# A change to a kernel

A Trainium2 kernel in raw Bass. Each change is traced through the code before it is run; then its result is given, and at the end why.

## The inputs

From the reference program:

~~~python
kernel_name = 'mk_gnn_resnorm_d2_gnn_r32_2d070c'
~~~

The reference program's inputs, by name, type and shape:

~~~text
x: float32 [3125, 64]
src: int32 [53125]
dst: int32 [53125]
edge_attr_3: float32 [53125, 3]
edge_attr_64: float32 [53125, 64]
L0_gnn_W: float32 [8, 64, 64]
L0_gnn_root: float32 [64, 64]
L0_gnn_gamma: float32 [64]
L0_gnn_beta: float32 [64]
L1_gnn_W1: float32 [64, 128]
L1_gnn_b1: float32 [128]
L1_gnn_W2: float32 [128, 64]
L1_gnn_b2: float32 [64]
L1_gnn_bn_gamma: float32 [64]
L1_gnn_bn_beta: float32 [64]
~~~

## The kernel

This version passes the check below. Parts that the changes do not touch are left out, as marked.

~~~python
from contextlib import ExitStack
import concourse.bass as bass
from concourse import mybir
F32 = mybir.dt.float32
I32 = mybir.dt.int32
I16 = mybir.dt.int16
U8 = mybir.dt.uint8
F8 = mybir.dt.float8e4
BF16 = mybir.dt.bfloat16
ALU = mybir.AluOpType
ACT = mybir.ActivationFunctionType
AX = mybir.AxisListType
def gnn_two_layers(nc, x, src, dst, ea3, ea64, wk_d, root_d, gamma0, beta0,
                   w1_d, b1_d, w2_d, b2_d, gamma1, beta1, out):
    P = 128
    N, C = x.shape
    E = src.shape[0]
    NK = wk_d.shape[0]
    HID = w1_d.shape[1]
    D = ea3.shape[1]
    SLOTS = 4
    CH = 8
    T = -(-E // (P * CH * SLOTS)) * CH * SLOTS
    NCH = T // CH
    AHEAD = SLOTS
    STEP = 2
    IDXS = STEP * CH
    GATHERED = CH * 16
    WIN = 12
    KIN = NK + 1
    ZW = KIN * WIN
    RW = CH * WIN
    NR = -(-(N + WIN) // RW)
    NPAD = NR * RW
    PN = 125
    NT = N // PN
    TPB = 7
    NB = -(-NT // TPB)
    NQ = -(-NT // 4)
    FULL = E // P
    REST = E - FULL * P
    BLK = -(-T // P)
    LASTROWS = FULL - (BLK - 1) * P
    TB = T - (BLK - 1) * P
    GROUP = 2
    GWIN = 20
    PAIRS = NT * GWIN
    G = T // GROUP
    GPC = CH // GROUP
    NA = -(-(N + GWIN) // 4) * 4
    MB = 4
    AB = 4 * PN
    NAB = -(-N // AB)
    SPLIT = 3
    HIGH_BITS = -0x0F0F0F10
    COUNT_SCALE = 512.0
    NOWHERE = -8192.0
    MAGIC = 12582912.0
    EPS = 1e-5
    assert N == PN * NT and NB <= 4 and BLK == 4 and D == 3 and NK == 8 and NAB == 7
    assert 0 <= LASTROWS < TB and P == 2 * C and HID == P and FULL == T - 1 and GPC == MB
    ctx = ExitStack()
    with ctx:
        def sb(name, shape, dt=F32):
            return ctx.enter_context(nc.sbuf_tensor(name, shape, dt))
        def sem(name):
            return ctx.enter_context(nc.semaphore(name))
        adj = sb("adj", [P, NT, NA], U8)
        src_col = sb("src_col", [P, T + AHEAD * CH], I32)
        idx = sb("idx", [P, AHEAD * CH], I32)
        dst_col = sb("dst_col", [P, T])
        rel = sb("rel", [P, T + STEP * CH])
        comb = sb("comb", [P, T + STEP * CH])
        srcp = sb("srcp", [P, T + STEP * CH])
        missed_row = sb("missed_row", [P, 1])
        missed_any = sb("missed_any", [1, 2], I32)
        base_f = sb("base_f", [1, T + 1])
        base = sb("base", [1, T], I32)
        turn = sb("turn", [1, G], I32)
        basis = sb("basis", [P, T + STEP * CH, KIN])
        place = adj[:, :, :].rearrange("p t w -> p (t w)").bitcast(F32)
        sizes = [BLK * P * D, BLK * P, BLK * P, D * T * 2, T * 4, T, T, T, T, T, T,
                 BLK * P, BLK * P, N]
        ends = [sum(sizes[:n + 1]) for n in range(len(sizes))]
        lead = NT * NA // 4 - ends[-1]
        (ea3_rows, src_rows_f, dst_rows_f, w_lohi, w_pair, real, missed, missed2, srcf, srcj, steps_bad,
         src_rows, dst_rows, xt) = (
            place[:, lead + e - n:lead + e] for n, e in zip(sizes, ends))
        ea3_rows = ea3_rows.rearrange("p (b e d) -> p b e d", b=BLK, e=P)
        src_rows_f = src_rows_f.rearrange("p (b e) -> p b e", b=BLK)
        dst_rows_f = dst_rows_f.rearrange("p (b e) -> p b e", b=BLK)
        src_rows = src_rows.bitcast(I32).rearrange("p (b e) -> p b e", b=BLK)
        dst_rows = dst_rows.bitcast(I32).rearrange("p (b e) -> p b e", b=BLK)
        w_lohi = w_lohi.rearrange("p (d t s) -> p d t s", d=D, s=2)
        w_pair = w_pair.rearrange("p (t s) -> p t s", s=4)
        whot = sb("whot", [P, 2, CH, ZW])
        ohp = sb("ohp", [P, 2, CH, PN], BF16)
        pair = sb("pair", [P, 2, CH, PAIRS], BF16)
        rows = sb("rows", [P, SLOTS, CH, P])
        z_sb = sb("z_sb", [P, 2, CH, KIN, WIN])
        agg = sb("agg", [P, 2, NPAD])
        x_nm = sb("x_nm", [PN, NT, C])
        u = sb("u", [P, N])
        xt = xt[0:C, :]
        hid = rows[:, :, :, :].rearrange("p s t c -> p (s t c)")[:, 0:N]
        xroot = u[0:PN, 0:NT * C].rearrange("p (t c) -> p t c", c=C)
        ident = sb("ident", [P, P])
        ones = sb("ones", [P, P])
        iota_i = pair[:, 0, 0:2, :].rearrange("p t w -> p (t w)").bitcast(I32)
        iota_h = sb("iota_h", [P, PAIRS], I16)
        iota_f = sb("iota_f", [P, PN])
        hot = sb("hot", [P, CH, WIN])
        wk = sb("wk", [C, NK, C])
        root = sb("root", [C, C])
        w1 = sb("w1", [P, HID])
        w2 = sb("w2", [HID, C])
        b1 = sb("b1", [HID, 1])
        vecs = sb("vecs", [PN, 5, C])
        h = pair[0:PN, :, :, :].rearrange("p s t w -> p (s t w)").bitcast(F32)[:, 0:NT * C].rearrange(
            "p (t c) -> p t c", c=C)
        sq = whot[0:PN, :, :, :].rearrange("p s t w -> p (s t w)")[:, 0:NT * C].rearrange("p (t c) -> p t c", c=C)
        x1 = z_sb[0:PN, :, :, :, :].rearrange("p b t k w -> p (b t k w)")[:, 0:NT * C].rearrange(
            "p (t c) -> p t c", c=C)
        res = xroot
        bank_sums = pair[0:PN, :, :, :].rearrange("p s t w -> p (s t w)").bitcast(F32)[
            :, NT * C:NT * C + 2 * NB * C].rearrange("p (n b c) -> p n b c", n=2, b=NB)
        inv_cnt = sb("inv_cnt", [PN, NT])
        mean = sb("mean", [PN, C])
        var = sb("var", [PN, C])
        std = sb("std", [PN, C])
        scale = sb("scale", [PN, C])
        ln_sum = sb("ln_sum", [PN, NT])
        ln_mean = sb("ln_mean", [PN, NT])
        ln_var = sb("ln_var", [PN, NT])
        ln_std = sb("ln_std", [PN, NT])
        ln_rstd = sb("ln_rstd", [PN, NT])
        over = h.rearrange("p t c -> p (t c)").bitcast(I32)[:, 0:NA // 4]
        over_f = sq.rearrange("p t c -> p (t c)")[:, 0:NA // 4]
        over_row = sb("over_row", [PN, 1])
        fb_idx = sb("fb_idx", [P, 1], I32)
        fb_rel = sb("fb_rel", [P, 2])
        fb_hot = sb("fb_hot", [P, RW])
        fb_whot = rows[:, 1, :, :].rearrange("p t c -> p (t c)")[:, 0:CH * ZW].rearrange(
            "p (t k w) -> p t k w", k=KIN, w=WIN)
        table = basis[0:PN, :, :].rearrange("p t k -> p (t k)").bitcast(BF16)[:, 0:NT * SPLIT * C].rearrange(
            "p (t c) -> p t c", c=SPLIT * C)
        x1_dram = nc.dram_tensor("x1_scratch", (N, C), F32).ap()
        ps = ctx.enter_context(nc.psum_tensor("ps", [P, 8, 512], F32))
        z_ps, t_ps, m_ps = ps[:, 0:2, :], ps[:, 2:4, :], ps[:, 4:4 + MB, :]
        pads_set = sem("pads_set")
        src_loaded, dst_loaded, ea3_loaded = sem("src_loaded"), sem("dst_loaded"), sem("ea3_loaded")
        x_loaded, weights_loaded, vecs_loaded = sem("x_loaded"), sem("weights_loaded"), sem("vecs_loaded")
        pool_step = sem("pool_step")
        ident_ready, iota_ready, ones_ready = sem("ident_ready"), sem("iota_ready"), sem("ones_ready")
        src_f_ready, dst_f_ready = sem("src_f_ready"), sem("dst_f_ready")
        src_turned, dst_turned, ea3_turned = sem("src_turned"), sem("dst_turned"), sem("ea3_turned")
        src_col_ready, dst_col_ready, basis_in = sem("src_col_ready"), sem("dst_col_ready"), sem("basis_in")
        base_ready = sem("base_ready")
        base_spread, missed_ready, missed_summed, flag_ready = (
            sem("base_spread"), sem("missed_ready"), sem("missed_summed"), sem("flag_ready"))
        over_ready, over_summed, over_flag_ready = sem("over_ready"), sem("over_summed"), sem("over_flag_ready")
        xt_turned, xt_ready, xroot_done, xroot_ready = (
            sem("xt_turned"), sem("xt_ready"), sem("xroot_done"), sem("xroot_ready"))
        idx_ready = sem("idx_ready")
        begun = sem("begun")
        gathered = [sem(f"gathered{s}") for s in range(SLOTS)]
        ea_loaded = [sem(f"ea_loaded{s}") for s in range(SLOTS)]
        ea_rest_loaded = sem("ea_rest_loaded")
        hot_ready, whot_ready, oh_ready = sem("hot_ready"), sem("whot_ready"), sem("oh_ready")
        whot_used = sem("whot_used")
        z_done, zsb_ready = sem("z_done"), sem("zsb_ready")
        t_ready, added = sem("t_ready"), sem("added")
        m_ready = sem("m_ready")
        agg_done, adj_kept = sem("agg_done"), sem("adj_kept")
        fb_ea, fb_z, fb_zsb, fb_done = sem("fb_ea"), sem("fb_z"), sem("fb_zsb"), sem("fb_done")
        fb_fetched = [sem("fb0_fetched"), sem("fb1_fetched")]
        fb_idx_ready = [sem("fb0_idx_ready"), sem("fb1_idx_ready")]
        fb_w, fb_t = [sem("fb0_w"), sem("fb1_w")], [sem("fb0_t"), sem("fb1_t")]
        fb_step, fb_added = [sem("fb0_step"), sem("fb1_step")], [sem("fb0_added"), sem("fb1_added")]
        turned0, counts_turned = sem("turned0"), sem("counts_turned")
        counts_read, half_kept, halves_added = sem("counts_read"), sem("half_kept"), sem("halves_added")
        h_ready = [sem("h0_ready"), sem("h1_ready")]
        h_summed = [sem("h0_summed"), sem("h1_summed")]
        sq_summed = [sem("sq0_summed"), sem("sq1_summed")]
        sums_ready = [sem("sums0_ready"), sem("sums1_ready")]
        centred = [sem("centred0"), sem("centred1")]
        squared = [sem("squared0"), sem("squared1")]
        vars_ready = [sem("vars0_ready"), sem("vars1_ready")]
        var_ready = [sem("var0_ready"), sem("var1_ready")]
        std_ready = [sem("std0_ready"), sem("std1_ready")]
        y_ready, exp_ready = sem("y_ready"), sem("exp_ready")
        ln_centred = [sem("ln_centred0"), sem("ln_centred1")]
        ln_squared = [sem("ln_squared0"), sem("ln_squared1")]
        ln_var_ready = [sem("ln_var0_ready"), sem("ln_var1_ready")]
        ln_std_ready = [sem("ln_std0_ready"), sem("ln_std1_ready")]
        x1_ready, x1_stored, out_ready, out_stored = (
            sem("x1_ready"), sem("x1_stored"), sem("out_ready"), sem("out_stored"))
        table_ready, adj_summed = sem("table_ready"), sem("adj_summed")
        u_act_ready, u_dve_ready = sem("u_act_ready"), sem("u_dve_ready")
        hid_ps_ready, hid_ready, h1_ps_ready = sem("hid_ps_ready"), sem("hid_ready"), sem("h1_ps_ready")
        dve_step = sem("dve_step")
        block = ctx.enter_context(nc.Block())
        def upper_halves(a):
            lead = [slice(None)] * (len(a.shape) - 1)
            return a.bitcast(BF16)[(*lead, slice(1, None, 2))]
        def node_major(a):
            return a.rearrange("(t p) c -> p t c", p=PN)
        def quad_tiles(b):
            return range(4 * b, min(4 * b + 4, NT))
        def halves_of(b):
            ts = quad_tiles(b)
            bank, at = (b, 0) if b < NQ - 1 else (7, P)
            return ps[0:PN, bank, at:at + len(ts) * P].rearrange("p (t a c) -> p t a c", a=2, c=C)
        def bank_tiles(b):
            return range(b * TPB, min((b + 1) * TPB, NT))
        ea64_full = ea64[0:FULL * P, :].rearrange("(t p) c -> p t c", p=P)
        adj8 = adj[:, :, :].bitcast(F8)
        @block.sync
        def _(sp):
            sp.wait_ge(pads_set, 3)
            def load_rows(tile, d, loaded, per):
                lead = (BLK - 1) * P * P
                view = d if per == 1 else d.rearrange("e d -> (e d)")
                sp.dma_start(tile[:, 0:BLK - 1], view[0:lead * per].rearrange(
                    "(b r k) -> r b k", b=BLK - 1, r=P)).then_inc(loaded, 16)
                sp.dma_start(tile[0:LASTROWS, BLK - 1], view[lead * per:FULL * P * per].rearrange(
                    "(r k) -> r k", r=LASTROWS)).then_inc(loaded, 16)
                sp.dma_start(tile[LASTROWS:LASTROWS + 1, BLK - 1, 0:REST * per],
                             view[FULL * P * per:E * per].rearrange("(r k) -> r k", r=1)).then_inc(loaded, 16)
            load_rows(src_rows, src, src_loaded, 1)
            load_rows(dst_rows, dst, dst_loaded, 1)
            load_rows(ea3_rows[:, :, :, :].rearrange("p b e d -> p b (e d)"), ea3, ea3_loaded, D)
            sp.dma_start(x_nm[:, :, :], node_major(x)).then_inc(x_loaded, 16)
            sp.dma_start(root[:, :], root_d).then_inc(weights_loaded, 16)
            sp.dma_start(wk[:, :, :], wk_d.rearrange("k i o -> i k o")).then_inc(weights_loaded, 16)
            sp.dma_start(w1[0:C, :], w1_d).then_inc(weights_loaded, 16)
            sp.dma_start(w1[C:P, :], w1_d).then_inc(weights_loaded, 16)
            sp.dma_start(w2[:, :], w2_d).then_inc(weights_loaded, 16)
            sp.dma_start(b1[:, :], b1_d.rearrange("(p a) -> p a", a=1)).then_inc(weights_loaded, 16)
            for n, v in enumerate((gamma0, beta0, b2_d, gamma1, beta1)):
                sp.dma_start(vecs[:, n, :], v.rearrange("(a c) -> a c", a=1).to_broadcast([PN, C])
                             ).then_inc(vecs_loaded, 16)
            def load_ea(c, s):
                sp.wait_ge(z_done, c * 2 + 2)
                sp.dma_start(rows[:, s, :, C:P], ea64_full[:, bass.ds(c * CH, CH), :]).then_inc(ea_loaded[s], 16)
            with sp.Fori(0, NCH // SLOTS - 1) as i:
                for s in range(SLOTS):
                    load_ea(i * SLOTS + s, s)
            for s in range(SLOTS - 1):
                load_ea(NCH - SLOTS + s, s)
            sp.wait_ge(z_done, NCH * 2)
            sp.dma_start(rows[0:REST, SLOTS - 1, CH - 1, C:P], ea64[FULL * P:E, :]).then_inc(ea_rest_loaded, 16)
            sp.wait_ge(ea_rest_loaded, 16)
            sp.dma_start(rows[:, SLOTS - 1, 0:CH - 1, C:P], ea64_full[:, FULL - CH + 1:FULL, :]).then_inc(
                ea_loaded[SLOTS - 1], 16)
            sp.wait_ge(flag_ready, 1)
            flag = sp.value_load(missed_any[0:1, 0:1], min_val=0, max_val=1 << 30)
            with sp.If(flag > 0):
                sp.wait_ge(agg_done, 1)
                with sp.Fori(0, FULL) as t:
                    sp.wait_ge(fb_added[0], t * NR + 1)
                    sp.dma_start(rows[:, 0, 0, C:P], ea64[bass.ds(t * P, P), :]).then_inc(fb_ea, 16)
                sp.wait_ge(fb_added[0], FULL * NR + 1)
                sp.dma_start(rows[0:REST, 0, 0, C:P], ea64[FULL * P:E, :]).then_inc(fb_ea, 16)
            for b in range(NB):
                ts = bank_tiles(b)
                sp.wait_ge(out_ready, b + 1)
                sp.dma_start(node_major(out)[:, ts[0]:ts[-1] + 1, :],
                             res[:, ts[0]:ts[-1] + 1, :]).then_inc(out_stored, 16)
            sp.wait_ge(out_stored, 16 * NB)
        @block.gpsimd
        def _(pool):
            nc.gpsimd.memset(ident[:, :], 0.0).then_inc(pool_step, 1)
            nc.gpsimd.iota(iota_i[:, :], pattern=[[1, PAIRS]], base=0, channel_multiplier=0).then_inc(iota_ready, 1)
            pool.wait_ge(pool_step, 1)
            nc.gpsimd.affine_select(out=ident[:, :], in_=ident[:, :], compare_op=ALU.not_equal, fill=1.0,
                                    base=0, pattern=[[-1, P]], channel_multiplier=1).then_inc(ident_ready, 1)
            with nc.Fori(0, NCH // SLOTS, engines=[pool.engine], head_slot={pool.engine: 0}) as i:
                for s in range(SLOTS):
                    c = i * SLOTS + s
                    if s % STEP == 0:
                        pool.wait_ge(idx_ready, i * (SLOTS // STEP) + (s // STEP + 1))
                    pool.wait_ge(z_done, c * 2 + 2)
                    pool.sem_inc(begun, 1)
                    for t in range(CH):
                        pool.indirect_dma_start(
                            rows[:, s, t, 0:C], None, x,
                            bass.IndirectOffsetOnAxis(ap=idx[:, s * CH + t:s * CH + t + 1], axis=0)).then_inc(gathered[s], 16)
            def gather_again(of, layer):
                with pool.Fori(0, T) as t:
                    pool.wait_ge(fb_idx_ready[layer], t + 1)
                    pool.wait_ge(fb_added[layer], t * NR + 1)
                    pool.sem_inc(begun, 1)
                    pool.indirect_dma_start(
                        rows[:, 0, 0, 0:C], None, of,
                        bass.IndirectOffsetOnAxis(ap=fb_idx[:, 0:1], axis=0)).then_inc(fb_fetched[layer], 16)
            pool.wait_ge(flag_ready, 1)
            flag = pool.value_load(missed_any[0:1, 0:1], min_val=0, max_val=1 << 30)
            with pool.If(flag > 0):
                pool.wait_ge(agg_done, 1)
                gather_again(x, 0)
            pool.wait_ge(over_flag_ready, 1)
            flag1 = pool.value_load(missed_any[0:1, 1:2], min_val=0, max_val=1 << 30)
            with pool.If(flag1 > 0):
                pool.wait_ge(x1_stored, 16)
                gather_again(x1_dram, 1)
        @block.tensor
        def _(pe):
            pe.wait_ge(ident_ready, 1)
            def turn_rows(dstp, rows_of, turned):
                for b in range(BLK):
                    n = P if b < BLK - 1 else TB
                    last = nc.tensor.transpose(dstp[:, b * P:b * P + n], rows_of(b)[0:n, :], ident[0:n, 0:n])
                last.then_inc(turned, 1)
            pe.wait_ge(src_f_ready, 1)
            turn_rows(ps[:, 4, :], lambda b: src_rows_f[:, b, :], src_turned)
            pe.wait_ge(dst_f_ready, 1)
            turn_rows(ps[:, 5, :], lambda b: dst_rows_f[:, b, :], dst_turned)
            pe.wait_ge(ones_ready, 1)
            pe.wait_ge(src_col_ready, 1)
            pe.wait_ge(base_ready, 1)
            nc.tensor.matmul(ps[:, 6, 0:T], ones[0:1, :], base_f[0:1, 0:T], start=True, stop=True)
            nc.tensor.matmul(ps[:, 4, 0:T], ones[0:1, :], base_f[0:1, 1:T + 1],
                             start=True, stop=True).then_inc(base_spread, 1)
            pe.wait_ge(ea3_loaded, 48)
            for d in range(D):
                turn_rows(ps[:, (0, 1, 7)[d], :], lambda b: ea3_rows[:, b, :, d], ea3_turned)
            pe.wait_ge(missed_ready, 1)
            nc.tensor.matmul(ps[0:1, 5, 0:1], missed_row[:, 0:1], ones[:, 0:1],
                             start=True, stop=True).then_inc(missed_summed, 1)
            pe.wait_ge(x_loaded, 16)
            for g in range(-(-NT // 4)):
                if g >= 2:
                    pe.wait_ge(xt_ready, g - 1)
                for j in range(4 * g, min(4 * g + 4, NT)):
                    last = nc.tensor.transpose(t_ps[0:C, g % 2, (j % 4) * PN:(j % 4 + 1) * PN],
                                               x_nm[:, j, :], ident[0:PN, 0:PN])
                last.then_inc(xt_turned, 1)
            pe.wait_ge(xt_ready, -(-NT // 4))
            pe.wait_ge(basis_in, 1)
            pe.wait_ge(weights_loaded, 96)
            for b in range(NB):
                for j in bank_tiles(b):
                    last = nc.tensor.matmul(ps[0:PN, b, (j % TPB) * C:(j % TPB + 1) * C],
                                            xt[:, j * PN:(j + 1) * PN], root[:, :], start=True, stop=True)
            last.then_inc(xroot_done, 1)
            pe.wait_ge(xroot_ready, 1)
            pe.wait_ge(flag_ready, 1)
            def count_pairs(c, g, n, par=0):
                t = g * GROUP + n
                if n == 0:
                    if t % (CH // 2) == 0:
                        pe.wait_ge(oh_ready, c * 2 + (t // (CH // 2) + 1))
                    pe.wait_ge(adj_kept, c * GPC + (g + 1))
                return nc.tensor.matmul(m_ps[0:PN, g, 0:PAIRS], ohp[:, par, t, :], pair[:, par, t, :],
                                        start=(n == 0), stop=(n == GROUP - 1), skip_group_check=True)
            def carry_over(c, g, par):
                t = g * GROUP + GROUP - 1
                at = pe.value_load(bass.AP(turn, offset=c * GPC + g, ap=[[G, 1], [1, 1]]))
                nc.tensor.matmul(
                    m_ps[0:PN, (g + 1) % MB, 0:PAIRS].rearrange("p (j w) -> p j w", w=GWIN)[:, :, 0],
                    ohp[:, par, t, :],
                    bass.AP(pair, offset=at + (par * CH + t) * PAIRS, ap=[[2 * CH * PAIRS, P], [GWIN, NT]]),
                    start=False, stop=True, skip_group_check=True).then_inc(m_ready, 1)
            def sum_ea(par, z_of):
                nc.tensor.matmul(t_ps[C:P, par, RW:2 * RW], ident[:, C:P], z_of[:, :, NK, :],
                                 start=True, stop=True)
            def through_kernels(par, z_of, ready):
                for k in range(NK):
                    low = C * (k % 2)
                    last = nc.tensor.matmul(t_ps[low:low + C, par, 0:RW], wk[:, k, :], z_of[0:C, :, k, :],
                                            start=(k < 2), stop=(k >= NK - 2))
                last.then_inc(ready, 1)
            def count_edges(par, hot_of):
                return nc.tensor.matmul(t_ps[0:C, par, RW:2 * RW], upper_halves(ones[:, 0:C]),
                                        upper_halves(hot_of)[:, :, NK * WIN:ZW], start=True, stop=True)
            pe.wait_ge(t_ready, 2)
            count_pairs(0, 0, 0)
            count_pairs(0, 0, 1).then_inc(m_ready, 1)
            count_pairs(0, 1, 0)
            count_pairs(0, 1, 1)
            def chunk(i, s, first=False):
                c, par = i * SLOTS + s, s % 2
                prev = 1 - par
                pe.wait_ge(gathered[s], i * GATHERED + GATHERED)
                pe.wait_ge(ea_loaded[s], i * 16 + 16)
                pe.wait_ge(whot_ready, c + 1)
                for t in range(CH):
                    g, n = t // GROUP, t % GROUP
                    if n == 0:
                        carry_over(c, g, par)
                    if g + 2 < GPC:
                        count_pairs(c, g + 2, n, par)
                    else:
                        count_pairs(i * SLOTS + (s + 1), g + 2 - GPC, n, prev)
                    half = t // (CH // 2)
                    if t % (CH // 2) == 0:
                        pe.wait_ge(zsb_ready, c * 2 + (half + 1))
                    at = (t % (CH // 2)) * ZW
                    last = nc.tensor.matmul(z_ps[:, half, at:at + ZW], rows[:, s, t, :], whot[:, par, t, :],
                                            start=True, stop=True)
                    if t % (CH // 2) == CH // 2 - 1:
                        last.then_inc(z_done, 1)
                    if t == CH // 2 - 1 and not first:
                        pe.wait_ge(zsb_ready, c * 2 + 2)
                        sum_ea(prev, z_sb[:, prev, :, :, :])
                        through_kernels(prev, z_sb[:, prev, :, :, :], t_ready)
                pe.wait_ge(added, c * CH + CH)
                count_edges(par, whot[:, par, :, :]).then_inc(whot_used, 1)
            for s in range(SLOTS):
                chunk(0, s, first=(s == 0))
            with pe.Fori(1, NCH // SLOTS) as i:
                for s in range(SLOTS):
                    chunk(i, s)
            pe.wait_ge(zsb_ready, NCH * 2 + 2)
            sum_ea(1, z_sb[:, 1, :, :, :])
            through_kernels(1, z_sb[:, 1, :, :, :], t_ready)
            flag = pe.value_load(missed_any[0:1, 0:1], min_val=0, max_val=1 << 30)
            with pe.If(flag > 0):
                pe.wait_ge(agg_done, 1)
                with pe.Fori(0, T) as t:
                    with pe.Fori(0, NR) as r:
                        n = t * NR + r
                        pe.wait_ge(fb_fetched[0], t * 16 + 16)
                        pe.wait_ge(fb_ea, t * 16 + 16)
                        pe.wait_ge(fb_w[0], n + 1)
                        for half in range(2):
                            last = nc.tensor.matmul(
                                z_ps[:, half, 0:CH // 2 * ZW], rows[:, 0, 0, :],
                                fb_whot[:, half * (CH // 2):(half + 1) * (CH // 2), :, :].rearrange(
                                    "p w k n -> p (w k n)"), start=True, stop=True)
                        last.then_inc(fb_z, 1)
                        pe.wait_ge(fb_zsb, n + 1)
                        count_edges(0, fb_whot[:, :, :, :].rearrange("p w k n -> p w (k n)"))
                        sum_ea(0, z_sb[:, 0, :, :, :])
                        through_kernels(0, z_sb[:, 0, :, :, :], fb_t[0])
            pe.wait_ge(agg_done, 2)
            for b in range(NQ - 1):
                for j in quad_tiles(b):
                    last = nc.tensor.transpose(ps[0:PN, b, (j % 4) * P:(j % 4 + 1) * P],
                                               agg[:, 0, j * PN:(j + 1) * PN], ident[:, :])
                last.then_inc(turned0, 1)
                if b == 1:
                    nc.tensor.transpose(ps[0:PN, 7, P:2 * P], agg[:, 0, (NT - 1) * PN:N], ident[:, :])
                    for j in range(NT):
                        last = nc.tensor.transpose(ps[0:PN, 7, j:j + 1], agg[0:1, 1, j * PN:(j + 1) * PN],
                                                   ident[0:1, 0:1])
                    last.then_inc(counts_turned, 1)
            def batch_sums(layer):
                for n, (wait, ready) in enumerate(((h_summed, sums_ready), (sq_summed, vars_ready))):
                    for b in range(NB):
                        pe.wait_ge(wait[layer], b + 1)
                        last = nc.tensor.matmul(ps[0:PN, 6 + n, 0:C], ones[0:PN, 0:PN], bank_sums[:, n, b, :],
                                                start=(b == 0), stop=(b == NB - 1))
                    last.then_inc(ready[layer], 1)
            batch_sums(0)
            def adj_part(b, j):
                return adj8[0:PN, j, b * AB:min((b + 1) * AB, N)]
            def sum_part(b, low):
                return ps[low:low + C, b, 0:min(AB, N - b * AB)]
            for tb in range(NB):
                pe.wait_ge(table_ready, tb + 1)
                for j in bank_tiles(tb):
                    for b in range(NAB):
                        nc.tensor.matmul(ps[:, b, 0:min(AB, N - b * AB)], table[:, j, 0:P], adj_part(b, j),
                                         start=(j == 0), stop=False, skip_group_check=True)
            pe.wait_ge(over_ready, 1)
            nc.tensor.matmul(ps[0:1, 7, 0:1], missed_row[:, 0:1], ones[:, 0:1], start=True, stop=False)
            nc.tensor.matmul(ps[0:1, 7, 0:1], over_row[:, 0:1], ones[0:PN, 0:1],
                             start=False, stop=True).then_inc(over_summed, 1)
            for b in range(NAB):
                for j in range(NT):
                    last = nc.tensor.matmul(sum_part(b, C * (j % 2)), table[:, j, P:P + C], adj_part(b, j),
                                            start=False, stop=(j >= NT - 2), skip_group_check=True)
                last.then_inc(adj_summed, 1)
            pe.wait_ge(over_flag_ready, 1)
            flag1 = pe.value_load(missed_any[0:1, 1:2], min_val=0, max_val=1 << 30)
            with pe.If(flag1 > 0):
                with pe.Fori(0, T) as t:
                    with pe.Fori(0, NR) as r:
                        n = t * NR + r
                        pe.wait_ge(fb_fetched[1], t * 16 + 16)
                        pe.wait_ge(fb_w[1], n + 1)
                        nc.tensor.matmul(ps[C:P, 7, 0:RW], rows[:, 0, 0, 0:C], fb_hot[:, :],
                                         start=True, stop=True).then_inc(fb_t[1], 1)
            def hid_bank(b):
                return (7, 0)[b % 2]
            for b in range(NAB):
                n = min(AB, N - b * AB)
                pe.wait_ge(u_act_ready, b + 1)
                pe.wait_ge(u_dve_ready, b + 1)
                if b >= 2:
                    pe.wait_ge(hid_ready, b - 1)
                nc.tensor.matmul(ps[:, hid_bank(b), 0:n], w1[:, :], u[:, b * AB:b * AB + n],
                                 start=True, stop=True).then_inc(hid_ps_ready, 1)
            for b in range(NB):
                for j in bank_tiles(b):
                    pe.wait_ge(hid_ready, j // 4 + 1)
                    last = nc.tensor.matmul(ps[0:PN, 1 + b, (j % TPB) * C:(j % TPB + 1) * C],
                                            hid[:, j * PN:(j + 1) * PN], w2[:, :], start=True, stop=True)
                last.then_inc(h1_ps_ready, 1)
            batch_sums(1)
        @block.scalar
        def _(act):
            def lay_out(first, to):
                nc.scalar.copy(bass.AP(idx, offset=to, ap=[[AHEAD * CH, P], [1, IDXS]]),
                               src_col[:, bass.ds(first, IDXS)]).then_inc(idx_ready, 1)
            act.wait_ge(src_col_ready, 1)
            for n in range(AHEAD // STEP):
                lay_out(n * IDXS, n * IDXS)
            for g in range(-(-NT // 4)):
                act.wait_ge(xt_turned, g + 1)
                n = min(4, NT - 4 * g) * PN
                nc.scalar.copy(xt[:, 4 * g * PN:4 * g * PN + n], t_ps[0:C, g % 2, 0:n]).then_inc(xt_ready, 1)
            act.wait_ge(xroot_done, 1)
            for b in range(NB):
                ts = bank_tiles(b)
                last = nc.scalar.copy(xroot[:, ts[0]:ts[-1] + 1, :],
                                      ps[0:PN, b, 0:len(ts) * C].rearrange("p (t c) -> p t c", c=C))
            last.then_inc(xroot_ready, 1)
            act.wait_ge(flag_ready, 1)
            def keep_pairs(c, g):
                start = act.value_load(bass.AP(base, offset=c * CH + g * GROUP, ap=[[T, 1], [1, 1]]))
                act.wait_ge(m_ready, c * GPC + (g + 1))
                act.wait_ge(adj_kept, c * GPC + (g + MB))
                nc.scalar.copy(bass.AP(adj, offset=start, ap=[[NT * NA, PN], [NA, NT], [1, GWIN]]),
                               m_ps[0:PN, g, 0:PAIRS].rearrange("p (j w) -> p j w", w=GWIN)
                               ).then_inc(adj_kept, 1)
            def keep_z(c, par, half):
                if half == 0:
                    act.wait_ge(t_ready, c + 1)
                act.wait_ge(z_done, c * 2 + (2 * SLOTS + half + 1))
                n = CH // 2
                nc.scalar.copy(z_sb[:, par, half * n:(half + 1) * n, :, :],
                               z_ps[:, half, 0:n * ZW].rearrange("p (w k n) -> p w k n", w=n, k=KIN)
                               ).then_inc(zsb_ready, 1)
            def two_chunks(i, first=False):
                for par in range(STEP):
                    c = i * STEP + par
                    for g in range(GPC):
                        keep_pairs(c, g)
                        if g == 0 and not (first and par == 0):
                            keep_z(i * STEP + (par - 1), 1 - par, 1)
                        elif g == GPC // 2:
                            keep_z(c, par, 0)
                lay_out((i * STEP + AHEAD) * CH, (i & 1) * IDXS)
# ... lines 547 to 550 left out
            def copy_fb_idx(layer):
                with act.Fori(0, T) as t:
                    act.wait_ge(fb_added[layer], t * NR + 1)
                    nc.scalar.copy(fb_idx[:, 0:1], src_col[:, bass.ds(t, 1)]).then_inc(fb_idx_ready[layer], 1)
                    if layer == 0:
                        with act.Fori(0, NR) as r:
# ... lines 557 to 568 left out
            for b in range(NQ):
                ts = quad_tiles(b)
                if b < NQ - 1:
                    act.wait_ge(turned0, b + 1)
                else:
                    act.wait_ge(counts_read, 1)
                nc.scalar.copy(h[:, ts[0]:ts[-1] + 1, :], halves_of(b)[:, :, 0, :]).then_inc(half_kept, 1)
# ... lines 576 to 616 left out
        def _(dve):
            steps = [0]
            def then_wait(instruction):
                steps[0] += 1
                instruction.then_inc(dve_step, 1)
                dve.wait_ge(dve_step, steps[0])
# ... lines 623 to 626 left out
            nc.vector.memset(base_f[0:1, T:T + 1], float(N))
            nc.vector.memset(fb_rel[:, :], 0.0).then_inc(z_done, 2 * SLOTS)
            nc.vector.memset(agg[:, :, :], 0.0)
            dve.wait_ge(src_loaded, 48)
# ... lines 631 to 680 left out
            then_wait(nc.vector.tensor_tensor(missed[0:1, 0:1], missed[0:1, 0:1], base_f[0:1, 0:1], ALU.add))
            nc.vector.reduce_sum(missed_row[:, :], missed[:, :], axis=AX.X).then_inc(missed_ready, 1)
            dve.wait_ge(missed_summed, 1)
            nc.vector.tensor_copy(missed_any[0:1, 0:1], ps[0:1, 5, 0:1]).then_inc(flag_ready, 1)
# ... lines 685 to 702 left out
            def each(v, n):
                return v.rearrange("p (t a) -> p t a", a=1).to_broadcast([P, v.shape[-1], n])
            def iota_to(n, tiles):
                return iota_f[:, 0:n].rearrange("p (a w) -> p a w", a=1).to_broadcast([P, tiles, n])
            def build_weights(c, par):
                dve.wait_ge(whot_ready, c)
                nc.vector.tensor_tensor(hot[:, :, :], iota_to(WIN, CH), each(rel[:, bass.ds(c * CH, CH)], WIN), ALU.is_equal
                                        ).then_inc(hot_ready, 1)
                dve.wait_ge(whot_used, c)
                dve.wait_ge(hot_ready, c + 1)
                nc.vector.tensor_tensor(
                    whot[:, par, :, :].rearrange("p t (k w) -> p t k w", k=KIN),
                    hot[:, :, :].rearrange("p t (a w) -> p t a w", a=1).to_broadcast([P, CH, KIN, WIN]),
                    basis[:, bass.ds(c * CH, CH), :].rearrange("p t (k a) -> p t k a", a=1
                                                               ).to_broadcast([P, CH, KIN, WIN]),
                    ALU.mult).then_inc(whot_ready, 1)
            def build_pairs(c, par, half):
                n = CH // 2
                for t in range(half * n, (half + 1) * n):
                    nc.vector.tensor_scalar(pair[:, par, t, :], iota_h[:, :], comb[:, bass.ds(c * CH + t, 1)], None,
                                            ALU.is_equal)
                nc.vector.tensor_tensor(ohp[:, par, half * n:(half + 1) * n, :], iota_to(PN, n),
                                        each(srcp[:, bass.ds(c * CH + half * n, n)], PN), ALU.is_equal
                                        ).then_inc(oh_ready, 1)
            def starts_of(c, ts):
                return [dve.value_load(bass.AP(base, offset=c * CH + t, ap=[[T, 1], [1, 1]])) for t in ts]
            def add_windows(c, par, at):
                dve.wait_ge(t_ready, c + 3)
                for t in range(CH):
                    view = bass.AP(agg, offset=at[t], ap=[[2 * NPAD, P], [NPAD, 2], [1, WIN]])
                    dve.wait_ge(added, c * CH + (t + 2 * CH))
                    nc.vector.tensor_tensor(
                        view, view, t_ps[:, par, 0:2 * RW].rearrange("p (a w) -> p a w", a=2)[:, :, t * WIN:(t + 1) * WIN],
                        ALU.add).then_inc(added, 1)
# ... lines 737 to 764 left out
            dve.wait_ge(added, T + 2 * CH)
            dve.sem_inc(agg_done, 1)
            def all_ranges(t, layer, into, of):
                nc.vector.tensor_copy(fb_rel[:, 0:1], dst_col[:, bass.ds(t, 1)]).then_inc(fb_step[layer], 1)
                with dve.Fori(0, NR) as r:
                    n = t * NR + r
# ... lines 771 to 774 left out
                    if layer == 0:
                        for w in range(CH):
                            last = nc.vector.tensor_tensor(
                                fb_whot[:, w, :, :],
                                fb_hot[:, w * WIN:(w + 1) * WIN].rearrange("p (a n) -> p a n", a=1
                                                                           ).to_broadcast([P, KIN, WIN]),
                                basis[:, bass.ds(t, 1), :].rearrange("p a k -> p k a").to_broadcast([P, KIN, WIN]),
                                ALU.mult)
                        last.then_inc(fb_w[0], 1)
                    else:
                        dve.sem_inc(fb_w[1], 1)
                    nc.vector.tensor_scalar(fb_rel[:, 0:1], fb_rel[:, 0:1], float(-RW), None, ALU.add)
                    dve.wait_ge(fb_t[layer], n + 1)
# ... lines 788 to 791 left out
            with dve.If(flag > 0):
# ... lines 793 to 795 left out
                with dve.Fori(0, T) as t:
                    all_ranges(t, 0, lambda r: agg[:, :, bass.ds(r * RW, RW)],
                               t_ps[:, 0, 0:2 * RW].rearrange("p (a w) -> p a w", a=2))
            dve.sem_inc(agg_done, 1)
            def tiles_of(a, b):
                ts = bank_tiles(b)
                return a[:, ts[0]:ts[-1] + 1, :]
            def spread(v, b):
                return v.rearrange("p (a c) -> p a c", a=1).to_broadcast([PN, len(bank_tiles(b)), C])
            def per_node(v, b):
                ts = bank_tiles(b)
                return v[:, ts[0]:ts[-1] + 1].rearrange("p (t a) -> p t a", a=1).to_broadcast([PN, len(ts), C])
            def sum_tiles(of, n, b, done):
                nc.vector.tensor_reduce(bank_sums[:, n, b, :], tiles_of(of, b).rearrange("p t c -> p c t"),
                                        AX.X, ALU.add).then_inc(done, 1)
            def batch_norm(layer, gamma, beta):
# ... lines 812 to 832 left out
                if layer == 0:
                    dve.wait_ge(y_ready, NB)
                else:
                    then_wait(last)
            def layer_norm(layer, to, ready):
# ... lines 838 to 858 left out
            def add_halves(b):
                ts = quad_tiles(b)
                dve.wait_ge(half_kept, b + 1)
                nc.vector.tensor_tensor(h[:, ts[0]:ts[-1] + 1, :], h[:, ts[0]:ts[-1] + 1, :], halves_of(b)[:, :, 1, :],
                                        ALU.add).then_inc(halves_added, 1)
            for b in range(NB):
                ts = bank_tiles(b)
                for q in range(-(-ts[0] // 4) if b else 0, ts[-1] // 4 + 1):
                    add_halves(q)
                if b == 0:
# ... lines 869 to 891 left out
            for b in range(NB):
                for part in range(SPLIT):
                    left = x1 if part == 0 else sq
                    kept = tiles_of(table, b)[:, :, part * C:(part + 1) * C]
                    if part < SPLIT - 1:
                        then_wait(nc.vector.tensor_copy(kept, tiles_of(left, b)))
                        then_wait(nc.vector.tensor_tensor(tiles_of(sq, b), tiles_of(left, b), kept, ALU.subtract))
                    else:
                        nc.vector.tensor_copy(kept, tiles_of(left, b)).then_inc(table_ready, 1)
            words = adj[0:PN, :, :].bitcast(I32)
# ... lines 902 to 905 left out
            then_wait(nc.vector.tensor_scalar(over_f[:, :], over[:, :], 0.0, None, ALU.not_equal))
            nc.vector.reduce_sum(over_row[:, :], over_f[:, :], axis=AX.X).then_inc(over_ready, 1)
            dve.wait_ge(over_summed, 1)
            nc.vector.tensor_copy(missed_any[0:1, 1:2], ps[0:1, 7, 0:1]).then_inc(over_flag_ready, 1)
            dve.wait_ge(over_flag_ready, 1)
            flag1 = dve.value_load(missed_any[0:1, 1:2], min_val=0, max_val=1 << 30)
            with dve.If(flag1 > 0):
# ... lines 913 to 915 left out
                with dve.Fori(0, T) as t:
                    all_ranges(t, 1, lambda r: agg[C:P, 1, bass.ds(r * RW, RW)], ps[C:P, 7, 0:RW])
                dve.sem_inc(fb_done, 1)
            for b in range(NAB):
                n = min(AB, N - b * AB)
# ... lines 921 to 937 left out
_INS = ["x", "src", "dst", "edge_attr_3", "edge_attr_64", "L0_gnn_W", "L0_gnn_root", "L0_gnn_gamma",
        "L0_gnn_beta", "L1_gnn_W1", "L1_gnn_b1", "L1_gnn_W2", "L1_gnn_b2", "L1_gnn_bn_gamma", "L1_gnn_bn_beta"]
def kernel(**inputs):
# ... lines 941 to 945 left out
    for name in _INS:
        a = np.ascontiguousarray(inputs[name])
        arrays[f"in_{name}"] = a
        args.append(nc.dram_tensor(f"in_{name}", a.shape, mybir.dt.from_np(a.dtype), kind="ExternalInput").ap())
    out = nc.dram_tensor("out", inputs["x"].shape, F32, kind="ExternalOutput").ap()
# ... lines 951 to 954 left out
~~~

## The check

Each version is built for the chip and then run in the instruction-level simulator with its race detector on. The run must end, and the outputs must be finite and agree with the reference within bounds. A version can fail by a data race, a semaphore race, a deadlock, NaN or inf, wrong values, a read of memory that it has not written, or a refusal by the build. The simulator fills memory that was never written with NaN and refuses most reads of bytes that still belong to an earlier tile.

## Change 1, to the kernel above

~~~diff
--- before.py
+++ after.py
@@ -26,6 +26,7 @@
     STEP = 2
     IDXS = STEP * CH
     GATHERED = CH * 16
+    PACE = CH // 2
     WIN = 12
     KIN = NK + 1
     ZW = KIN * WIN
@@ -286,6 +287,9 @@
                         pool.indirect_dma_start(
                             rows[:, s, t, 0:C], None, x,
                             bass.IndirectOffsetOnAxis(ap=idx[:, s * CH + t:s * CH + t + 1], axis=0)).then_inc(gathered[s], 16)
+                        if t % PACE == PACE - 1:
+                            pool.wait_ge(gathered[s], i * GATHERED + t * 16)
+                            pool.sem_inc(begun, 1)
             def gather_again(of, layer):
                 with pool.Fori(0, T) as t:
                     pool.wait_ge(fb_idx_ready[layer], t + 1)
~~~

### Trace

1. The diff by hunks.
   - Hunk 1 adds `PACE = CH // 2`, a Python constant of 4. It takes no memory.
   - Hunk 2, in the Pool gather loop: after `t` = 3 and `t` = 7 it adds `pool.wait_ge(gathered[s], i * GATHERED + t * 16)` and `pool.sem_inc(begun, 1)`. It touches semaphores `gathered[0..3]` and `begun`; no buffer, bank or shape changes.

2. Does `PACE` collide with a name or leave its range? `CH` is 8, so `t % PACE == PACE - 1` holds for `t` = 3 and 7 only. `t` and `s` are Python integers, and `i` is the loop value already used in `i * (SLOTS // STEP) + ...`. The threshold has the same affine form as existing waits. Nothing here blocks the build.

3. Increments on `gathered[s]`. Each indirect gather carries `.then_inc(gathered[s], 16)`, with eight per trip and one trip per `i` for each slot. The total per trip is 128 = `GATHERED`. For `i` = 0, `s` = 0:
   - Before the first new wait the gathers `t` = 0, 1, 2, 3 have been issued, 64 counts in all, and the wait asks for 0 + 3*16 = 48.
   - Before the second new wait all eight have been issued, 128 counts, and the wait asks for 7*16 = 112.

   For a middle `i` = 5 the thresholds are 688 and 752, with 704 and 768 issued. On the last trip, `i` = `NCH // SLOTS - 1`, the same shortfall of 16 appears twice. No threshold exceeds what has been issued.

4. Can the new wait hang Pool? The gathers ahead of it need only `idx_ready` and `z_done`, whose waits come earlier in the trip and have passed. At least 48 of 64 counts arrive without help from another engine. PE waits for the full 128 and then advances `z_done`; Pool reaches its 128th count by itself. No cycle forms.

5. Does the extra `begun` increment disturb a consumer? The printed lines show only `pool.sem_inc(begun, 1)`, and no printed wait on `begun`. Part of `two_chunks` and `copy_fb_idx` is left out, so a consumer there cannot be judged. Pool adds three increments per chunk in place of one, in its own queue order. Nothing printed fails by it.

6. Which increments meet the wait for 48? Four gathers into the same semaphore can be in flight together, since nothing between `t` = 0 and `t` = 3 waits for a completion. The Trainium skill's DMA page states that each SWDGE transfer has 16 engines posting +1 separately, that nothing orders DMAs across the 16 engines, and that with two DMAs in flight on one semaphore an early count of the later one can fill in for the earlier one. So 48 may be gathers 0, 1, 2 complete, or 12 counts from each of the four, or 0, 1, 3 complete with 2 outstanding. The wait is therefore met by different sets of increments.

7. Could earlier waits make the count exact after all? At `i` = 1 the first 128 counts are settled: PE waited for `i * GATHERED + GATHERED` before the matmuls that raise `z_done`, and Pool's `z_done` wait for the reused slot follows. That fixes the base of 128, but not the 48 above it. Nor does queue order fix it, since the same page says issue on one queue does not order completion. At `t` = 7 the ambiguity returns with 112 of 128; even if the first three had landed, the remaining gathers are unordered.

8. Does any data depend on the early wait? PE still waits for the full 128 before reading `rows[:, s, t, :]`, and `idx` slots are rewritten only in `lay_out`, whose guard includes PE progress through `m_ready`. So values should stay right; the data side closes. The ambiguity of the semaphore wait does not need a wrong byte to exist.

9. How the original avoids this: the printed DMA waits ask for the whole count outstanding (48 for three loads, 96 for six weight loads, 128 per slot trip), and `ea_rest_loaded` is a separate semaphore waited on alone. The new waits are the first printed ones to ask for part of what is in flight.

10. Weighing: no data race, hang, wrong value or refusal follows from the printed lines. The one fault is the pair of partial waits on `gathered[s]`, present on the first trip of slot 0 at `t` = 3 on every schedule. The race detector is expected to report a semaphore race there. The remaining doubt is whether it treats Pool's gathers as completing in order.

Verdict before the run: it fails with a semaphore race (chance of passing: 10 in 100).

### Result

The version failed with a semaphore race.

~~~text
SemaphoreRace: Pool (I-236) waits for semaphore $133 gathered0 >= 48, which can be met by Pool (I-221) (incremented it to 16), Pool (I-224) (incremented it to 32), Pool (I-227) (incremented it to 48) and also by Pool (I-224) (incremented it to 32), Pool (I-227) (incremented it to 48), Pool (I-230) (incremented it to 64): on hardware the wait may pass after either.
~~~

## Trying a fix

Step 6 found it. Pool I-236 is the added wait at `i` = 0, `s` = 0, `t` = 3 for `gathered0` >= 48; I-221, I-224, I-227 and I-230 are gathers 0 to 3. The wait must precede the fourth increment, and likewise at `t` = 7.

~~~diff
--- before.py
+++ after.py
@@ -285,10 +285,10 @@
                     pool.sem_inc(begun, 1)
                     for t in range(CH):
+                        if t % PACE == PACE - 1:
+                            pool.wait_ge(gathered[s], i * GATHERED + t * 16)
+                            pool.sem_inc(begun, 1)
                         pool.indirect_dma_start(
                             rows[:, s, t, 0:C], None, x,
                             bass.IndirectOffsetOnAxis(ap=idx[:, s * CH + t:s * CH + t + 1], axis=0)).then_inc(gathered[s], 16)
-                        if t % PACE == PACE - 1:
-                            pool.wait_ge(gathered[s], i * GATHERED + t * 16)
-                            pool.sem_inc(begun, 1)
             def gather_again(of, layer):
                 with pool.Fori(0, T) as t:
~~~

Before gather `t` = 3 exactly 48 counts of the trip are issued, before `t` = 7 exactly 112, so each wait needs them all and the later gather is ordered after it. Earlier trips are settled through PE's wait for 128 and `z_done`. No threshold exceeds what is issued, so no hang follows. The remaining risk is a consumer of `begun` in left-out lines, which the three increments per chunk could disturb; that is unlikely. Chance of passing: 91 in 100.

The patched version passed the check.

The passing run confirms that with each wait placed before the fourth and eighth gather the race is gone; it was not run on a chip. The patch cures the fault and keeps both waits, both thresholds and the extra `begun` increments. It gives up one overlap: gathers `t` = 3 and 7 are no longer in flight during the wait. The forecast's word on `begun` consumers was a guess at left-out lines.

## Why change 1 failed

The Trainium skill's DMA page gives the rule: nothing orders DMAs across the 16 engines, and those in flight on one semaphore can fill each other's counts. A wait is sound when any increment that it does not count is ordered after it, or after the increments that it counts. Before the change the only printed waiter, PE, asked for all 128 of each trip, and the next trip's gathers followed through `z_done`.

On a chip the printed data looks safe (not run): the early wait gates only Pool's later issue and `pool.sem_inc(begun, 1)`, PE still waits for all 128 before reading `rows`, and no printed line waits on `begun`. Left-out lines could, so checker only is likely.

The trace in hindsight. The forecast was right by the right cause. Step 6 decided it, and the counts of step 3 that it rests on hold. The result settles step 10's doubt: the detector does not take Pool's gathers as completing in order. Step 5 rested partly on left-out lines for `begun`; the patched version keeps three increments per chunk, so the checker does not object to them.

To carry over. When a wait is added among DMAs in flight on one semaphore, compare its threshold with everything issued on that semaphore so far: a lower threshold can be met by different DMAs, unless the skipped one is ordered after the wait or after the completion of those that the wait counts. Otherwise, ask for the whole count or give the skipped one its own semaphore.
